# A change to a kernel

A Trainium2 kernel in raw Bass. Each change is traced through the code before it is run; then its result is given, and at the end why.

## The inputs

The reference program's inputs, by name, type and shape:

~~~text
x: float32 [32, 256, 512]
ctx_512: float32 [32, 256, 256]
L0_xattn_Wq: float32 [512, 512]
L0_xattn_bq: float32 [512]
L0_xattn_Wk: float32 [256, 512]
L0_xattn_bk: float32 [512]
L0_xattn_Wv: float32 [256, 512]
L0_xattn_bv: float32 [512]
L0_xattn_gamma: float32 [512]
L0_xattn_beta: float32 [512]
L1_xattn_Wq: float32 [512, 512]
L1_xattn_bq: float32 [512]
L1_xattn_Wk: float32 [256, 512]
L1_xattn_bk: float32 [512]
L1_xattn_Wv: float32 [256, 512]
L1_xattn_bv: float32 [512]
L1_xattn_Wo: float32 [512, 512]
L1_xattn_bo: float32 [512]
~~~

## The kernel

This version passes the check below. Parts that the changes do not touch are left out, as marked.

~~~python
from contextlib import ExitStack
import concourse.bass as bass
from concourse import mybir
F32 = mybir.dt.float32
F32R = mybir.dt.float32r
ALU = mybir.AluOpType
ACT = mybir.ActivationFunctionType
AX_X = mybir.AxisListType.X
P = 128
BANKS = 8
LOWEST = -3.4028235e38
EPS = 1e-6
FRONT = {"xT", "cT", "rb", "y", "s0", "rs", "wc", "pr"}
def tiles(name, n):
    return [(name, k) for k in range(n)]
STEADY = (tiles("xT", 4) + tiles("cT", 2) + tiles("y", 2) + tiles("nT", 4) + tiles("rb", 1) + tiles("s0", 2)
          + tiles("y1", 2) + [("wc", 0), ("rs", 0), ("wc", 1)] + tiles("s1", 2) + tiles("pr", 2) + tiles("pt", 2)
          + [("pr", 2), ("pc", 0), ("pr", 3), ("pc", 1)] + tiles("out", 4))
PREP0 = tiles("wqT0", 4) + tiles("wkT0", 2) + tiles("wqk0", 2) + tiles("u0", 1)
# ... lines 20 to 33 left out
BANK = place_banks()
def front_only(order):
    return [t for t in order if t[0] in FRONT]
def insert_after(order, tile, extra):
    at = order.index(tile) + 1
    return order[:at] + extra + order[at:]
FIRST = insert_after(insert_after(insert_after(front_only(STEADY), ("y", 1), PREP1A), ("s0", 1), PREP1B),
                     ("pr", 3), PREP1C)
FIRST = PREP0 + FIRST
LATE = (2, 3)
BANK["late", 2], BANK["late", 3] = 0, 1
BEFORE_LAST = [t for t in STEADY if t[0] != "out" or t[1] not in LATE]
LAST = insert_after([t for t in STEADY if t[0] not in FRONT], ("y1", 1), [("late", 2)])
LAST = insert_after(LAST, ("s1", 1), [("late", 3)])
class Iteration:
    def __init__(self, pairs, known, j=None):
        self.pairs, self.known, self.j = pairs, known, j
        self.front = j is not None or known < pairs
        self.back = j is not None or known > 0
        self.parity = known % 2
        self.before_last, self.last = j is None and known == pairs - 1, j is None and known == pairs
    def times(self, per, plus):
        return self.known * per + plus if self.j is None else self.j * (2 * per) + (self.known * per + plus)
# ... lines 57 to 62 stand in the diff
            return sum(1 for t in order[:end] if BANK[t] == b)
        if self.j is None and self.known == 0:
            return upto(FIRST, FIRST.index(tile) + 1)
        first, steady = upto(FIRST, len(FIRST)), upto(STEADY, len(STEADY))
        if self.last:
            before = first + (self.known - 2) * steady + upto(BEFORE_LAST, len(BEFORE_LAST))
            return before + upto(LAST, LAST.index(tile) + 1)
        return self.times(steady, first - steady + upto(STEADY, STEADY.index(tile) + 1))
def two_cross_attentions(nc, x, ctx, wq0, bq0, wk0, bk0, wv0, bv0, gamma, beta,
                         wq1, bq1, wk1, bk1, wv1, bv1, wo1, bo1, out):
    S, T, D = x.shape
    M, C = ctx.shape[1:]
    PAIRS = S // 2
    KD, KC = D // P, C // P
    J = 2 * T // P
    RT, RM = T // P, M // P
    SCALE = float(D) ** -0.5
    assert (T, M, D, C) == (256, 256, 512, 256) and wq0.shape == (D, D)
# ... lines 81 to 83 left out
    with ExitStack() as whole:
        def sb(name, shape, dt=F32, scope=whole):
            return scope.enter_context(nc.sbuf_tensor(name, shape, dt))
        def pair(name, shape, scope=whole):
            return sb(name + "_hi", shape, F32R, scope), sb(name + "_lo", shape, F32R, scope)
        def sem(name):
            return whole.enter_context(nc.semaphore(name))
        psum = [whole.enter_context(nc.psum_tensor(f"bank{b}", [P, 512], F32)) for b in range(BANKS)]
        ident = sb("ident", [P, P])
        ones_r = sb("ones_r", [P, P], F32R)
        WQK = [pair("wqk0", [P, KD, C]), pair("wqk1", [P, KD, C])]
        WV0 = pair("wv0", [P, KC, D])
        WVO = pair("wvo", [P, KC, D])
        terms = [sb("terms0", [P, KD + KC + 1]), sb("terms1", [P, KD + KC + 1])]
        ccol = [t[:, KD:KD + KC + 1] for t in terms]
        u_b = [sb("u0_b", [P, D]), sb("u1_b", [P, D])]
        bv0_b = sb("bv0_b", [P, D])
        gamma_b = sb("gamma_b", [P, D])
        beta_b = sb("beta_b", [P, D])
        gamma_col, bv1_col = sb("gamma_col", [P, KD]), sb("bv1_col", [P, KD])
# ... lines 104 to 109 stand in the diff
        N = sb("n", [P, J, D])
        rs = sb("rs", [P, J])
        prod = [sb("prod0", [P, D]), sb("prod1", [P, D])]
        bias2 = sb("bias2", [P, D])
        w_lo_sum = Y[1][:, 0, :]
        r0 = sb("r0", [P, J])
# ... lines 116 to 123 stand in the diff
        rstd = sb("rstd", [P, J])
        waited = sb("waited", [P, 2])
        minus_half = sb("minus_half", [P, J])
        CT_even, CN_even = pair("cT_even", [P, KC, J * P]), pair("cn_even", [P, J, C])
        with ExitStack() as stage0:
            wq0_sb = sb("wq0_sb", [P, KD, D], scope=stage0)
            wk0_sb = sb("wk0_sb", [P, KC, D], scope=stage0)
            wv0_sb = sb("wv0_sb", [P, KC, D], scope=stage0)
            wqT0 = sb("wqT0", [P, KD, D], scope=stage0)
            wkT0 = sb("wkT0", [P, KD, C], scope=stage0)
        CT_odd, CN_odd = pair("cT_odd", [P, KC, J * P]), pair("cn_odd", [P, J, C])
        W = pair("w", [P, 2, RM, T])
        WC = pair("wc", [P, 2, KC, T])
        CT, CN = [CT_even, CT_odd], [CN_even, CN_odd]
        with ExitStack() as stage1:
            wq1_sb = sb("wq1_sb", [P, KD, D], scope=stage1)
            wqT1 = sb("wqT1", [P, KD, D], scope=stage1)
            wk1_sb = sb("wk1_sb", [P, KC, D], scope=stage1)
            wkT1 = sb("wkT1", [P, KD, C], scope=stage1)
            wv1_sb = sb("wv1_sb", [P, KC, D], scope=stage1)
            wvT1 = sb("wvT1", [P, KD, C], scope=stage1)
            wo1_sb = sb("wo1_sb", [P, KD, D], scope=stage1)
            bo1_b = sb("bo1_b", [P, D], scope=stage1)
            bq0_b = sb("bq0_b", [P, D], scope=stage1)
            bk0_b = sb("bk0_b", [P, D], scope=stage1)
            bq1_b = sb("bq1_b", [P, D], scope=stage1)
            bk1_b = sb("bk1_b", [P, D], scope=stage1)
            betaq = sb("betaq", [P, KD], scope=stage1)
            dots = [sb(f"dots{n}", [P, KD + KC + 1], scope=stage1) for n in range(2)]
        NT = pair("nT", [P, KD, J * P])
        Y1 = pair("y1", [P, KC, J * P])
        PT = pair("pt", [P, 2, RM, T])
        PC = pair("pc", [P, 2, KC, T])
        E1 = sb("e1", [P, 2, RT, M])
        R = sb("r", [P, J, D])
        filled = [sem(f"filled{b}") for b in range(BANKS)]
        emptied = [sem(f"emptied{b}") for b in range(BANKS)]
        x_loaded = [sem("x_even_loaded"), sem("x_odd_loaded")]
        ctx_loaded = sem("ctx_loaded")
        last_stored = sem("last_stored")
        ROWS = 4
        rows_in_or_stored = sem("rows_in_or_stored")
        wq0_loaded = [sem(f"wq0_block{k}_loaded") for k in range(KD)]
        loaded = {n: sem(f"{n}_loaded") for n in
                  ("wk0", "wv0", "rows0", "rows1", "cols", "wq1", "wk1", "wv1", "wo1")}
        ident_ready, consts_ready, zeroed = sem("ident_ready"), sem("consts_ready"), sem("zeroed")
        wv0_hi, wv0_ready, gscale_ready = sem("wv0_rounded"), sem("wv0_ready"), sem("gscale_ready")
        dots_ready, u_ready, c_ready = sem("dots_ready"), sem("u_ready"), sem("c_ready")
        bvwo_ready, beta_added = sem("bvwo_ready"), sem("beta_added_to_bo")
        prep_hi = sem("prep_hi")
# ... lines 174 to 186 stand in the diff
            return psum[BANK[tile]]
        def wait_filled(eng, it, name, k=0):
            eng.wait_ge(filled[BANK[name, k]], it.fill((name, k)))
        def wait_emptied(eng, it, name, k=0):
            eng.wait_ge(emptied[BANK[name, k]], it.fill((name, k)))
        before_last = Iteration(PAIRS, PAIRS - 1)
        def residual_of(it):
            return XN[1 - before_last.parity] if it.last else R
        def run(eng, iteration):
            iteration(Iteration(PAIRS, 0))
            with eng.Fori(0, (PAIRS - 2) // 2) as j:
                iteration(Iteration(PAIRS, 1, j))
                iteration(Iteration(PAIRS, 2, j))
            iteration(Iteration(PAIRS, PAIRS - 1))
            iteration(Iteration(PAIRS, PAIRS))
        @block.sync
        def _(sp):
            def known_early(it, value):
                if it.j is not None:
# ... lines 206 to 213 left out
            sp.dma_start(wk0_sb[:], wk0.rearrange("(k p) e -> p k e", p=P)).then_inc(loaded["wk0"], 16)
            for t, v in ((bq0_b, bq0), (bk0_b, bk0)):
                sp.dma_start(t[:], v.partition_broadcast(P)).then_inc(loaded["rows0"], 16)
            sp.dma_start(XN[0][:], rows_of(x_rows, 0)).then_inc(x_loaded[0], 16)
            sp.dma_start(ctxn[:], rows_of(ctx_rows, 0)).then_inc(ctx_loaded, 16)
            sp.dma_start(wv0_sb[:], wv0.rearrange("(k p) e -> p k e", p=P)).then_inc(loaded["wv0"], 16)
            for t, v in ((bv0_b, bv0), (gamma_b, gamma), (beta_b, beta), (bo1_b, bo1)):
                sp.dma_start(t[:], v.partition_broadcast(P)).then_inc(rows_in_or_stored, 16)
            sp.dma_start(wq1_sb[:], wq1.rearrange("(k p) e -> p k e", p=P)).then_inc(loaded["wq1"], 16)
            for t, v in ((bq1_b, bq1), (bk1_b, bk1)):
                sp.dma_start(t[:], v.partition_broadcast(P)).then_inc(loaded["rows1"], 16)
            with nc.allow_non_contiguous_dma("two vectors, one element per partition"):
                for t, v in ((gamma_col, gamma), (bv1_col, bv1)):
                    sp.dma_start(t[:], by_partition(v)).then_inc(loaded["cols"], 16)
            sp.dma_start(wk1_sb[:], wk1.rearrange("(k p) e -> p k e", p=P)).then_inc(loaded["wk1"], 16)
# ... lines 229 to 236 stand in the diff
                if it.back and not it.last:
# ... lines 238 to 244 stand in the diff
                        .then_inc(x_loaded[1 - it.parity], 16)
                    sp.wait_ge(filled[BANK["cT", KC - 1]], cT_filled)
                    sp.wait_ge(cn_lo, cn_cut)
                    sp.dma_start(ctxn[:], rows_of(ctx_rows, upcoming)).then_inc(ctx_loaded, 16)
                if it.back and not it.before_last and not it.last:
                    for j in range(J):
                        sp.wait_ge(emptied[BANK["out", j]], out_made[j])
                    sp.dma_start(rows_of(out_rows, finished), R[:]).then_inc(rows_in_or_stored, 16)
                if it.last:
                    for j in range(J):
                        wait_emptied(sp, *((it, "late", j) if j in LATE else (before_last, "out", j)))
                    sp.dma_start(rows_of(out_rows, (PAIRS - 2) * J * P), R[:]).then_inc(rows_in_or_stored, 16)
                    for j in range(J):
                        wait_emptied(sp, it, "out", j)
                        start = ((PAIRS - 1) * J + j) * P
                        sp.dma_start(out_rows[start:start + P, :], residual_of(it)[:, j, :]).then_inc(last_stored, 16)
            run(sp, iteration)
            sp.wait_ge(rows_in_or_stored, 16 * (ROWS + PAIRS - 1))
            sp.wait_ge(last_stored, 16 * J)
        @block.tensor
        def _(pe):
            def begin(it, name, k=0):
                n = it.fill((name, k))
                if it.j is not None or n > 1:
                    pe.wait_ge(emptied[BANK[name, k]], n - 1)
                return at((name, k))
            def end(mm, name, k=0):
                mm.then_inc(filled[BANK[name, k]], 1)
# ... lines 273 to 306 left out
            def prepare0(it):
                pe.wait_ge(ident_ready, 2)
                for k in range(KD):
                    pe.wait_ge(wq0_loaded[k], 16)
                    for e in range(KD):
                        mm = pe.transpose(at(("wqT0", e))[:, k * P:(k + 1) * P], wq0_sb[:, k, e * P:(e + 1) * P],
# ... lines 313 to 318 left out
                spread(it, "u0", terms[0])
# ... lines 320 to 343 left out
            def transpose_inputs(it):
                xn = XN[it.parity]
                pe.wait_ge(x_loaded[it.parity], it.loads())
# ... lines 347 to 365 left out
            def spread_r0(it):
                pe.wait_ge(r0s_ready, it.times(1, 1))
                spread(it, "rb", r0s)
            def scores0(it):
                ct = CT[it.parity]
# ... lines 371 to 374 left out
                for b in range(2):
                    dst = begin(it, "s0", b)
                    for mt in range(RM):
                        m0 = b * M + mt * P
                        part = dst[:, mt * T:(mt + 1) * T]
                        terms = []
                        for c in range(KC):
                            terms += passes([h[:, c, m0:m0 + P] for h in ct],
                                            [h[:, c, b * T:(b + 1) * T] for h in Y])
                        mm = product(part, terms)
                    end(mm, "s0", b)
            def scores1(it):
                ct = CT[1 - it.parity]
                for c in range(KC):
                    wait_emptied(pe, it, "y1", c)
                for b in range(2):
                    dst = begin(it, "s1", b)
                    for tt in range(RT):
                        t0 = b * T + tt * P
# ... lines 394 to 398 left out
                    end(mm, "s1", b)
            def weigh(it, name, b, cn, probs):
                dst = begin(it, name, b)
                for ct in range(KC):
                    terms = []
                    for mt in range(RM):
                        terms += passes([h[:, b * RM + mt, ct * P:(ct + 1) * P] for h in cn],
                                        [h[:, b, mt, :] for h in probs])
                    mm = product(dst[:, ct * T:(ct + 1) * T], terms)
                end(mm, name, b)
            def weigh0(it, b):
                pe.wait_ge(w_lo, it.times(2 * RM, (b + 1) * RM))
                if b == 0:
                    pe.wait_ge(cn_lo, it.times(1, 1))
                weigh(it, "wc", b, CN[it.parity], W)
            def row_sums(it):
                pe.wait_ge(w_lo_added, it.times(1, 1))
                dst = begin(it, "rs")
                end(product(dst[:], [(ones_r[:], W[0][:, :, mt, :]) for mt in range(RM)] + [(ones_r[:], w_lo_sum)]),
                    "rs")
            def transpose_probs(it, b):
                wait_emptied(pe, it, "s1", b)
                transposes(it, "pt", b, [E1[:, b, tt, mt * P:(mt + 1) * P] for mt in range(RM) for tt in range(RT)])
            def apply(it, name, j, source, left, right):
                b, tt = divmod(j, RT)
# ... lines 424 to 430 left out
            def iteration(it):
                begin_it = it.j is None and it.known == 0
                if begin_it:
                    prepare0(it)
                if it.front:
                    transpose_inputs(it)
                    project(it, "y", "xT", WQK[0], XT)
                if begin_it:
                    prepare1a(it)
                if it.back:
                    transpose_n(it)
                if it.front:
                    spread_r0(it)
                    scores0(it)
                if begin_it:
                    prepare1b(it)
                if it.back:
# ... lines 448 to 450 left out
                if it.front:
# ... lines 452 to 454 left out
                if it.back:
# ... lines 456 to 458 left out
                if it.front:
                    if begin_it:
# ... lines 461 to 463 left out
                if it.back:
                    transpose_probs(it, 0)
                    transpose_probs(it, 1)
                for b in range(2):
                    if it.front:
                        apply(it, "pr", 2 + b, "wc", WC, WV0)
                    if it.back:
                        wait_emptied(pe, it, "pt", b)
                        weigh(it, "pc", b, CN[1 - it.parity], PT)
                if begin_it:
                    prepare1c(it)
                if it.back:
# ... lines 476 to 481 left out
        def _(act):
            def round_bank(it, name, k, dst, bias=None):
                wait_filled(act, it, name, k)
                if bias is not None:
                    i = act.activation(dst, at((name, k))[:], ACT.Identity, bias=bias)
                else:
                    i = act.activation(dst, at((name, k))[:], ACT.Copy)
                i.then_inc(hi[name] if name in hi else prep_hi, 1)
            def copy_bank(it, name, k, dst):
                wait_filled(act, it, name, k)
                act.activation(dst, at((name, k))[:], ACT.Copy).then_inc(emptied[BANK[name, k]], 1)
            def two(t, g):
                return t[:, 2 * g:2 * g + 2, :].rearrange("p k c -> p (k c)")
            def round_weights(it, L, k, scale):
                g, h = divmod(k, 2)
                wait_filled(act, it, f"wqk{L}", g)
                act.activation(WQK[L][0][:, k, :], at((f"wqk{L}", g))[:, h * C:(h + 1) * C], ACT.Copy,
                               scale=scale).then_inc(prep_hi, 1)
            def prepare0(it):
# ... lines 501 to 505 left out
                copy_bank(it, "u0", 0, u_b[0][:])
# ... lines 507 to 509 left out
                    copy_bank(it, "wqT1", e, wqT1[:, e, :])
                for g in range(2):
                    copy_bank(it, "wkT1", g, two(wkT1, g))
            def prepare1b(it):
                for g in range(2):
                    copy_bank(it, "wvT1", g, two(wvT1, g))
                act.wait_ge(gscale_ready, 1)
                for k in range(KD):
                    round_weights(it, 1, k, gscale[:, k:k + 1])
            def cut_v0(it):
                act.wait_ge(loaded["wv0"], 16)
                act.activation(WV0[0][:], wv0_sb[:], ACT.Copy).then_inc(wv0_hi, 1)
            def prepare1c(it):
                copy_bank(it, "u1", 0, u_b[1][:])
                act.wait_ge(c_ready, 2)
                for c in range(KC):
                    round_bank(it, "wvo", c, WVO[0][:, c, :])
            def softmax0(it):
                for b in range(2):
# ... lines 529 to 535 stand in the diff
                    act.wait_ge(rinv0_ready, it.times(2, b + 1))
                    for mt in range(RM):
                        q = b * RM + mt
                        act.activation(W[0][:, b, mt, :], E0[:, b, mt, :], ACT.Copy,
# ... lines 540 to 548 stand in the diff
            def bias_of_rows(it, j):
                wait_emptied(act, it, "rs")
                act.activation(bias[j], bv0_b[:], ACT.Copy, scale=rs[:, j:j + 1]).then_inc(bias_ready, 1)
            def row_terms(it, blocks):
                for j in blocks:
# ... lines 554 to 559 stand in the diff
                begin_it = it.j is None and it.known == 0
                if begin_it:
                    prepare0(it)
                if it.front:
                    for k in range(KD):
                        round_bank(it, "xT", k, XT[0][:, k, :])
                    for c in range(KC):
                        round_bank(it, "cT", c, CT[it.parity][0][:, c, :])
                    act.wait_ge(ctx_loaded, it.times(16, 16))
# ... lines 569 to 574 stand in the diff
                    prepare1a(it)
                if it.back:
                    for k in range(KD):
                        round_bank(it, "nT", k, NT[0][:, k, :])
# ... lines 579 to 591 stand in the diff
                    if begin_it:
                        act.wait_ge(rows_in_or_stored, 16 * ROWS)
                    for b in range(2):
                        round_bank(it, "wc", b, halves(WC[0], b))
                        bias_of_rows(it, b)
                    for j in range(2, J):
                        bias_of_rows(it, j)
                if it.back:
                    softmax1(it)
                if begin_it:
                    prepare1c(it)
                if it.back:
                    for b in range(2):
# ... lines 605 to 610 stand in the diff
            counted = {"prep": 0, "dots": 0}
            def low(it, name, k, dst, high, bias=None, per=0, back=0):
                dve.wait_ge(hi[name], it.times(per, k + 1 - back * per))
                src = at((name, k))[:]
                if bias is not None:
                    i = dve.scalar_tensor_tensor(dst, src, bias, high.bitcast(F32), ALU.add, ALU.subtract)
                else:
                    i = dve.tensor_tensor(dst, src, high.bitcast(F32), ALU.subtract)
                i.then_inc(emptied[BANK[name, k]], 1)
            def low_weights(it, name, k, parts, bank_parts, scales):
                counted["prep"] += len(parts)
                dve.wait_ge(prep_hi, counted["prep"])
                for (high, lo), src, scale in zip(parts, bank_parts, scales):
                    i = dve.scalar_tensor_tensor(lo, src, scale, high.bitcast(F32), ALU.mult, ALU.subtract)
                i.then_inc(emptied[BANK[name, k]], 1)
            def low_wqk(it, L, scale_of):
                for g in range(KD // 2):
                    bank = at((f"wqk{L}", g))
# ... lines 629 to 631 left out
            def dot(dst, a, b):
# ... lines 633 to 636 left out
                i = dve.tensor_tensor_reduce(N[:, n % J, :], a, b, 1.0, 0.0, ALU.mult, ALU.add, dst)
# ... lines 638 to 643 left out
            def wk_bq(L, wk, bq, bk):
# ... lines 645 to 648 left out
                dve.tensor_scalar(ccol[L], dots[L][:, KD:], SCALE, None, ALU.mult).then_inc(c_ready, 1)
            def prepare0(it):
                for e in (1, 3):
                    wait_filled(dve, it, "wqT0", e)
                    dve.tensor_copy(wqT0[:, e, :], at(("wqT0", e))[:]).then_inc(emptied[BANK["wqT0", e]], 1)
                wait_filled(dve, it, "wkT0", 1)
                dve.tensor_copy(wkT0[:, 2:4, :].rearrange("p k c -> p (k c)"), at(("wkT0", 1))[:])\
                   .then_inc(emptied[BANK["wkT0", 1]], 1)
# ... lines 657 to 663 left out
                dve.tensor_scalar(terms[0][:, :KD], dots[0][:, :KD], SCALE, None, ALU.mult).then_inc(u_ready, 1)
                low_wqk(it, 0, lambda k: SCALE)
            def prepare1a(it):
                dve.wait_ge(loaded["cols"], 16 * 2)
                dve.tensor_scalar(gscale[:], gamma_col[:], SCALE, None, ALU.mult).then_inc(gscale_ready, 1)
                dve.wait_ge(rows_in_or_stored, 16 * ROWS)
                dve.tensor_tensor(bo1_b[:], bo1_b[:], beta_b[:], ALU.add).then_inc(beta_added, 1)
            def cut_v0(it):
                dve.wait_ge(wv0_hi, 1)
                dve.tensor_tensor(WV0[1][:], wv0_sb[:], WV0[0][:].bitcast(F32), ALU.subtract).then_inc(wv0_ready, 1)
            def row_terms1(it):
# ... lines 675 to 679 left out
                dve.tensor_tensor(terms[1][:, :KD], dots[1][:, :KD], gscale[:], ALU.mult).then_inc(u_ready, 1)
                wait_filled(dve, it, "q1")
                dve.tensor_tensor(bq1_b[:], at(("q1", 0))[:], bq1_b[:], ALU.add).then_inc(emptied[BANK["q1", 0]], 1)
            def beta_wq1(it):
                dve.wait_ge(rows_in_or_stored, 16 * ROWS)
                for e in range(KD):
                    wait_emptied(dve, it, "wqT1", e)
                    dot(betaq[:, e:e + 1], wqT1[:, e, :], beta_b[:])
                dots_done()
            def prepare1b(it):
                low_wqk(it, 1, lambda k: gscale[:, k:k + 1])
            def column_terms1(it):
                wait_emptied(dve, it, "q1")
                dve.wait_ge(loaded["wk1"], 16)
                wk_bq(1, wk1_sb, bq1_b, bk1_b)
            def finish_beta(it):
                dve.wait_ge(beta_added, 1)
                wait_filled(dve, it, "bo1")
                dve.tensor_tensor(beta_b[:], at(("bo1", 0))[:], bo1_b[:], ALU.add)\
                   .then_inc(emptied[BANK["bo1", 0]], 1)
# ... lines 700 to 715 stand in the diff
                    if b == 0:
                        wait_emptied(dve, it, "rb")
                    wait_filled(dve, it, "s0", b)
                    dve.memset(waited[:, b:b + 1], 0.0)
# ... lines 720 to 746 stand in the diff
                    q = slice(b * RM, (b + 1) * RM)
                    dve.reciprocal(rinv0[:, q], sum0[:, q]).then_inc(rinv0_ready, 1)
                for b in range(2):
                    for mt in range(RM):
                        q = b * RM + mt
                        dve.wait_ge(hi["w"], it.times(2 * RM, q + 1))
                        dve.scalar_tensor_tensor(W[1][:, b, mt, :], E0[:, b, mt, :], rinv0[:, q:q + 1],
                                                 W[0][:, b, mt, :].bitcast(F32), ALU.mult, ALU.subtract)\
                           .then_inc(w_lo, 1)
            def output(it, j, name="out", pair_of=None):
                wait_filled(dve, it, name, j)
                dve.wait_ge(resid_ready, (pair_of or it).times(J, j + 1 - J))
                r = residual_of(pair_of or it)
                dve.scalar_tensor_tensor(r[:, j, :], at((name, j))[:], rinv1[:, j:j + 1], r[:, j, :],
                                         ALU.mult, ALU.add).then_inc(emptied[BANK[name, j]], 1)
            def norm_and_output(it):
                xn = XN[it.parity]
                def add(j):
                    wait_filled(dve, it, "pr", j)
                    dve.wait_ge(x_biased, it.times(J, j + 1))
                    dve.tensor_tensor(xn[:, j, :], at(("pr", j))[:], xn[:, j, :], ALU.add)\
                       .then_inc(emptied[BANK["pr", j]], 1)
# ... lines 769 to 771 left out
                def aggregate(b):
                    for j in range(b * RT, (b + 1) * RT):
                        dve.bn_aggr(mv[:, j, :], stats[:, j, :]).then_inc(mv_ready, 1)
                    dve.wait_ge(mv_ready, it.times(J, (b + 1) * RT))
                    q = slice(b * RT, (b + 1) * RT)
                    dve.tensor_scalar(var_eps[:, q], mv[:, q, 1], EPS, None, ALU.add).then_inc(var_ready, 1)
                def normalise(j):
                    dve.wait_ge(rstd_ready, it.times(2, j // RT + 1))
                    dve.tensor_scalar(N[:, j, :], xn[:, j, :], mv[:, j, 0:1], rstd[:, j:j + 1], ALU.subtract,
                                      ALU.mult).then_inc(n_ready, 1)
                def cut_pc(b):
                    low(it, "pc", b, halves(PC[1], b), halves(PC[0], b), per=2, back=1)
                def cut_pt(b):
                    low(it, "pt", b, halves(PT[1], b), halves(PT[0], b), per=2, back=1)
                if it.front:
                    add(0)
                    statistics(0)
                    add(1)
                if it.back:
                    cut_pt(0)
                    cut_pt(1)
                if it.front:
                    statistics(1)
                if it.back:
                    wait_emptied(dve, it, "s1", 1)
                    if it.last:
                        wait_emptied(dve, it, "late", 3)
                    dve.reciprocal(rinv1[:], sum1[:]).then_inc(rinv1_ready, 1)
                if it.front:
                    dve.wait_ge(stats_ready, it.times(J, RT))
                    add(2)
                    aggregate(0)
                    statistics(2)
                if it.back:
                    cut_pc(0)
                if it.front:
                    if it.back:
# ... lines 809 to 812 left out
                    add(3)
# ... lines 814 to 817 left out
                if it.back:
# ... lines 819 to 822 left out
                if it.back:
                    dve.wait_ge(rinv1_ready, it.times(1, 0))
                    output(it, 0)
                    if it.front and not it.before_last:
                        dve.wait_ge(stats_ready, it.times(J, J))
                    output(it, 1)
                if it.front and not it.before_last:
                    if not it.back:
                        dve.wait_ge(stats_ready, it.times(J, J))
                    aggregate(1)
                    if not it.back:
                        finish_beta(it)
                if it.back and not it.before_last:
                    output(it, 2)
                if it.front and not it.before_last:
                    normalise(2)
                    normalise(3)
                if it.back and not it.before_last:
                    output(it, 3)
            def halves(t, b):
                return t[:, b].rearrange("p k t -> p (k t)")
            def iteration(it):
                begin_it = it.j is None and it.known == 0
                if begin_it:
                    prepare0(it)
                if it.front:
                    for k in range(KD):
# ... lines 850 to 856 stand in the diff
                    prepare1a(it)
                    cut_v0(it)
                if it.back:
                    for k in range(KD):
                        low(it, "nT", k, NT[1][:, k, :], NT[0][:, k, :], per=KD, back=1)
                if it.front:
                    maxima0(it)
                if begin_it:
                    beta_wq1(it)
                if it.front:
                    normalise0(it)
                if begin_it:
                    row_terms1(it)
                if it.back:
                    for c in range(KC):
                        low(it, "y1", c, Y1[1][:, c, :], Y1[0][:, c, :], bias=ccol[1][:, c:c + 1], per=KC, back=1)
                if it.front:
                    wait_filled(dve, it, "rs")
                    for j in range(J):
                        q = slice(j * P, (j + 1) * P)
                        i = dve.tensor_tensor_reduce(halves(E0, 0)[:, q], at(("rs", 0))[:, q], ident[:], 1.0, 0.0,
                                                     ALU.mult, ALU.add, rs[:, j:j + 1])
                    i.then_inc(emptied[BANK["rs", 0]], 1)
                    for b in range(2):
                        low(it, "wc", b, halves(WC[1], b), halves(WC[0], b), per=2)
                if begin_it:
# ... lines 883 to 886 left out
                if it.back:
# ... lines 888 to 891 left out
                if begin_it:
# ... lines 893 to 895 left out
        def _(pool):
# ... lines 897 to 903 left out
            def cut_ctx(it):
                pool.wait_ge(hi["cn"], it.times(1, 1))
                pool.tensor_tensor(CN[it.parity][1][:], ctxn[:], CN[it.parity][0][:].bitcast(F32), ALU.subtract)\
                    .then_inc(cn_lo, 1)
            def bv_wo():
                pool.wait_ge(loaded["wo1"], 16)
                pool.wait_ge(loaded["cols"], 16 * 2)
                pool.wait_ge(u_ready, 2)
                pool.tensor_tensor(wq1_sb[:], wo1_sb[:], bv1_col[:].unsqueeze(2).to_broadcast([P, KD, D]), ALU.mult)\
                    .then_inc(bvwo_ready, 1)
                for half in (2, 1):
                    pool.wait_ge(bvwo_ready, 3 - half)
                    pool.tensor_tensor(wq1_sb[:, 0:half, :], wq1_sb[:, 0:half, :], wq1_sb[:, half:2 * half, :],
                                       ALU.add).then_inc(bvwo_ready, 1)
            def rstds(it):
                for b in range(2):
                    pool.wait_ge(var_ready, it.times(2, b + 1))
                    q = slice(b * RT, (b + 1) * RT)
                    pool.tensor_tensor(rstd[:, q], var_eps[:, q], minus_half[:, q], ALU.pow).then_inc(rstd_ready, 1)
            def row_products(it, blocks):
                for j in blocks:
                    pool.wait_ge(n_ready, it.times(J, j + 1 - J))
# ... lines 926 to 931 stand in the diff
                                   W[1][:, :, 1, :].bitcast(F32), ALU.add).then_inc(w_lo_added, 1)
            def add_bias(it):
                xn = XN[it.parity]
                for j in range(J):
                    pool.wait_ge(bias_ready, it.times(J, j + 1))
                    pool.tensor_tensor(xn[:, j, :], bias[j], xn[:, j, :], ALU.add).then_inc(x_biased, 1)
            def scale_n(it):
                if not it.last:
                    pool.wait_ge(rows_in_or_stored, it.times(16, 16 * (ROWS - 1)))
                r = residual_of(it)
                for j in range(J):
                    pool.wait_ge(n_ready, it.times(J, j + 1 - J))
                    pool.tensor_tensor(r[:, j, :], N[:, j, :], gamma_b[:], ALU.mult).then_inc(scaled_ready, 1)
            def add_beta(it, blocks):
                r = residual_of(it)
                for j in blocks:
# ... lines 948 to 962 stand in the diff
                    add_beta(it, (0, 1))
                if it.j is None and it.known == 0:
                    bv_wo()
                if it.front:
                    add_bias(it)
                if it.back:
                    add_beta(it, (2, 3))
                if it.front:
                    rstds(it)
            def guarded(it):
                if it.j is None and it.known == 0:
                    iteration(it)
                    wait_emptied(pool, it, "u1")
                    wait_emptied(pool, it, "bo1")
                else:
# ... lines 978 to 997 left out
~~~

## The check

Each version is built for the chip and then run in the instruction-level simulator with its race detector on. The run must end, and the outputs must be finite and agree with the reference within bounds. A version can fail by a data race, a semaphore race, a deadlock, NaN or inf, wrong values, a read of memory that it has not written, or a refusal by the build. The simulator fills memory that was never written with NaN and refuses most reads of bytes that still belong to an earlier tile.

## Change 1, to the kernel above

~~~diff
--- before.py
+++ after.py
@@ -57,6 +57,12 @@
     def loads(self):
         n = 16 * (self.known // 2 + 1)
         return n if self.j is None else self.j * 16 + n
+    def next_loads(self):
+        n = 16 * ((self.known + 1) // 2 + 1)
+        return n if self.j is None else self.j * 16 + n
+    @property
+    def more(self):
+        return self.j is not None or self.known < self.pairs - 1
     def fill(self, tile):
         b = BANK[tile]
         def upto(order, end):
@@ -104,6 +110,8 @@
         gscale = sb("gscale", [P, KD])
         XN = [sb("x_even", [P, J, D]), sb("x_odd", [P, J, D])]
         ctxn = sb("ctxn", [P, J, C])
+        with ExitStack() as between_projections:
+            xprod = sb("xprod", [P, J, D], scope=between_projections)
         XT = pair("xT", [P, KD, J * P])
         Y = pair("y", [P, KC, J * P])
         E0 = sb("e0", [P, 2, RM, T])
@@ -116,8 +124,8 @@
         r0s = sb("r0s", [P, J])
         RB = sb("rb", [P, J * P])
         bias = [prod[0][:], prod[1][:], bias2[:], RB[:]]
-        mx0, neg0, sum0, rinv0 = (sb(n, [P, J]) for n in ("mx0", "neg0", "sum0", "rinv0"))
-        r1, mx1, top1, neg1, sum1, rinv1 = (sb(n, [P, J]) for n in ("r1", "mx1", "top1", "neg1", "sum1", "rinv1"))
+        neg0, sum0, rinv0 = (sb(n, [P, J]) for n in ("neg0", "sum0", "rinv0"))
+        r1, r1s, negmx1, neg1, sum1, rinv1 = (sb(n, [P, J]) for n in ("r1", "r1s", "negmx1", "neg1", "sum1", "rinv1"))
         stats = sb("stats", [P, J, 6])
         mv = sb("mv", [P, J, 2])
         var_eps = sb("var_eps", [P, J])
@@ -174,13 +182,13 @@
         hi = {n: sem(f"{n}_hi_ready") for n in ("xT", "cT", "cn", "y", "w", "wc", "nT", "y1", "pt", "pc")}
         cn_lo, w_lo, w_lo_added = sem("cn_lo_ready"), sem("w_lo_ready"), sem("w_lo_added")
         r0_ready, r0s_ready, exp0_ready = sem("r0_ready"), sem("r0s_ready"), sem("exp0_ready")
-        mx0_ready, neg0_ready, rinv0_ready = sem("mx0_ready"), sem("neg0_ready"), sem("rinv0_ready")
+        xprod_ready, r1s_ready = sem("xprod_ready"), sem("r1s_ready")
+        neg0_ready, rinv0_ready = sem("neg0_ready"), sem("rinv0_ready")
         bias_ready, x_biased = sem("bias_ready"), sem("x_biased")
         stats_ready, mv_ready = sem("stats_ready"), sem("mv_ready")
         var_ready, rstd_ready, n_ready = sem("var_ready"), sem("rstd_ready"), sem("n_ready")
         prod_ready, r1_ready = sem("prod_ready"), sem("r1_ready")
-        mx1_ready, top1_ready, neg1_ready, rinv1_ready = (sem("mx1_ready"), sem("top1_ready"),
-                                                          sem("neg1_ready"), sem("rinv1_ready"))
+        negmx1_ready, neg1_ready, rinv1_ready = sem("negmx1_ready"), sem("neg1_ready"), sem("rinv1_ready")
         scaled_ready, resid_ready = sem("scaled_ready"), sem("resid_ready")
         block = whole.enter_context(nc.Block())
         def at(tile):
@@ -229,8 +237,7 @@
             sp.dma_start(wv1_sb[:], wv1.rearrange("(k p) e -> p k e", p=P)).then_inc(loaded["wv1"], 16)
             sp.dma_start(wo1_sb[:], wo1.rearrange("(k p) e -> p k e", p=P)).then_inc(loaded["wo1"], 16)
             def iteration(it):
-                more = it.j is not None or it.known < PAIRS - 1
-                if more:
+                if it.more:
                     upcoming = known_early(it, it.times(J * P, J * P))
                     cT_filled = known_early(it, it.fill(("cT", KC - 1)))
                     cn_cut = known_early(it, it.times(1, 1))
@@ -238,7 +245,7 @@
                     finished = known_early(it, it.times(J * P, -J * P))
                     n_made = known_early(it, it.times(J, 0))
                     out_made = [known_early(it, it.fill(("out", j))) for j in range(J)]
-                if more:
+                if it.more:
                     if it.back:
                         sp.wait_ge(n_ready, n_made)
                     sp.dma_start(XN[1 - it.parity][:], rows_of(x_rows, upcoming))\
@@ -529,7 +536,9 @@
                     act.wait_ge(neg0_ready, it.times(2, b + 1))
                     for mt in range(RM):
                         q = b * RM + mt
-                        e = act.activation(E0[:, b, mt, :], E0[:, b, mt, :], ACT.Exp,
+                        if mt == RM - 1:
+                            wait_emptied(act, it, "s0", b)
+                        e = act.activation(E0[:, b, mt, :], E0[:, b, mt, :], ACT.Exp, scale=-1.0,
                                            bias=neg0[:, q:q + 1], accum_out=sum0[:, q:q + 1])
                     e.then_inc(exp0_ready, 1)
                 for b in range(2):
@@ -540,9 +549,9 @@
                                        scale=rinv0[:, q:q + 1]).then_inc(hi["w"], 1)
             def softmax1(it):
                 for b in range(2):
-                    act.wait_ge(neg1_ready, it.times(2, b - 1))
                     for tt in range(RT):
                         q = b * RT + tt
+                        act.wait_ge(neg1_ready, it.times(J, q + 1 - J))
                         e = act.activation(E1[:, b, tt, :], at(("s1", b))[:, tt * M:(tt + 1) * M], ACT.Exp,
                                            bias=neg1[:, q:q + 1], accum_out=sum1[:, q:q + 1])
                     e.then_inc(emptied[BANK["s1", b]], 1)
@@ -554,6 +563,16 @@
                     act.wait_ge(prod_ready, it.times(J, j + 1 - J))
                     act.activation(prod[j % 2][:], prod[j % 2][:], ACT.Copy,
                                    accum_out=r1[:, j:j + 1]).then_inc(r1_ready, 1)
+            def shifted_row_terms(it):
+                act.wait_ge(r1_ready, it.times(J, 0))
+                act.activation(r1s[:], r1[:], ACT.Identity, bias=ccol[1][:, KC:KC + 1]).then_inc(r1s_ready, 1)
+            def next_row_terms0(it):
+                for j in range(J):
+                    act.wait_ge(xprod_ready, it.times(J, j + 1))
+                    act.activation(xprod[:, j, :], xprod[:, j, :], ACT.Copy,
+                                   accum_out=r0[:, j:j + 1]).then_inc(r0_ready, 1)
+                act.wait_ge(r0_ready, it.times(J, 2 * J))
+                act.activation(r0s[:], r0[:], ACT.Identity, bias=ccol[0][:, KC:KC + 1]).then_inc(r0s_ready, 1)
             def halves(t, b):
                 return t[:, b].rearrange("p k t -> p (k t)")
             def iteration(it):
@@ -569,6 +588,9 @@
                     act.activation(CN[it.parity][0][:], ctxn[:], ACT.Copy).then_inc(hi["cn"], 1)
                     if begin_it:
                         cut_v0(it)
+                if it.back:
+                    row_terms(it, (0, 1))
+                if it.front:
                     for c in range(KC):
                         round_bank(it, "y", c, Y[0][:, c, :], bias=ccol[0][:, c:c + 1])
                 if begin_it:
@@ -579,13 +601,13 @@
                 if it.front:
                     copy_bank(it, "rb", 0, RB[:])
                 if it.back:
-                    row_terms(it, (0, 1))
+                    row_terms(it, (2, 3))
+                    shifted_row_terms(it)
                 if it.front:
                     softmax0(it)
                 if begin_it:
                     prepare1b(it)
                 if it.back:
-                    row_terms(it, (2, 3))
                     for c in range(KC):
                         round_bank(it, "y1", c, Y1[0][:, c, :], bias=ccol[1][:, c:c + 1])
                 if it.front:
@@ -605,6 +627,8 @@
                         round_bank(it, "pt", b, halves(PT[0], b))
                     for b in range(2):
                         round_bank(it, "pc", b, halves(PC[0], b))
+                if it.more:
+                    next_row_terms0(it)
             run(act, iteration)
         @block.vector
         def _(dve):
@@ -700,16 +724,15 @@
             def prepare1c(it):
                 for c in range(KC):
                     low_weights(it, "wvo", c, [[h[:, c, :] for h in WVO]], [at(("wvo", c))[:]], [1.0])
-            def row_terms0(it):
-                dve.wait_ge(x_loaded[it.parity], it.loads())
-                if it.j is None and it.known == 0:
-                    wait_emptied(dve, it, "u0")
+            def first_row_terms0():
+                dve.wait_ge(x_loaded[0], 16)
+                wait_emptied(dve, Iteration(PAIRS, 0), "u0")
                 for j in range(J):
-                    if it.j is not None or it.known or j:
-                        dve.wait_ge(r0_ready, it.times(J, j))
-                    dve.tensor_tensor_reduce(RB[:], XN[it.parity][:, j, :], u_b[0][:], 1.0, 0.0, ALU.mult,
+                    if j:
+                        dve.wait_ge(r0_ready, j)
+                    dve.tensor_tensor_reduce(RB[:], XN[0][:, j, :], u_b[0][:], 1.0, 0.0, ALU.mult,
                                              ALU.add, r0[:, j:j + 1]).then_inc(r0_ready, 1)
-                dve.wait_ge(r0_ready, it.times(J, J))
+                dve.wait_ge(r0_ready, J)
                 dve.tensor_scalar(r0s[:], r0[:], ccol[0][:, KC:KC + 1], None, ALU.add).then_inc(r0s_ready, 1)
             def maxima0(it):
                 for b in range(2):
@@ -720,27 +743,20 @@
                     for mt in range(RM):
                         q = b * RM + mt
                         i = dve.tensor_tensor_reduce(E0[:, b, mt, :], at(("s0", b))[:, mt * T:(mt + 1) * T],
-                                                     RB[:, b * T:(b + 1) * T], 1.0, LOWEST, ALU.add, ALU.max,
-                                                     mx0[:, q:q + 1])
-                        i.then_inc(*((emptied[BANK["s0", b]], 1) if mt == RM - 1 else (mx0_ready, 1)))
-                    dve.wait_ge(mx0_ready, it.times(2, b + 1))
-                    wait_emptied(dve, it, "s0", b)
-                    q = slice(b * RM, (b + 1) * RM)
-                    dve.tensor_scalar(neg0[:, q], mx0[:, q], -1.0, None, ALU.mult).then_inc(neg0_ready, 1)
+                                                     RB[:, b * T:(b + 1) * T], -1.0, -LOWEST, ALU.add, ALU.min,
+                                                     neg0[:, q:q + 1])
+                        i.then_inc(*((emptied[BANK["s0", b]], 1) if mt == RM - 1 else (neg0_ready, 1)))
             def maxima1(it):
-                s = ccol[1][:, KC:KC + 1]
-                dve.wait_ge(r1_ready, it.times(J, 0))
+                dve.wait_ge(r1s_ready, it.times(1, 0))
                 for b in range(2):
                     wait_filled(dve, it, "s1", b)
                     q = slice(b * RT, (b + 1) * RT)
-                    dve.tensor_reduce(mx1[:, q], at(("s1", b))[:].rearrange("p (t m) -> p t m", t=RT), AX_X,
-                                      ALU.max).then_inc(mx1_ready, 1)
-                    dve.wait_ge(mx1_ready, it.times(2, b - 1))
-                    dve.scalar_tensor_tensor(top1[:, q], r1[:, q], s, mx1[:, q], ALU.add, ALU.add)\
-                       .then_inc(top1_ready, 1)
-                    dve.wait_ge(top1_ready, it.times(2, b - 1))
-                    dve.scalar_tensor_tensor(neg1[:, q], r1[:, q], s, top1[:, q], ALU.add, ALU.subtract)\
-                       .then_inc(neg1_ready, 1)
+                    dve.tensor_reduce(negmx1[:, q], at(("s1", b))[:].rearrange("p (t m) -> p t m", t=RT), AX_X,
+                                      ALU.max, negate=True).then_inc(negmx1_ready, 1)
+                    dve.wait_ge(negmx1_ready, it.times(2, b - 1))
+                    for q in range(b * RT, (b + 1) * RT):
+                        dve.tensor_scalar(neg1[:, q:q + 1], negmx1[:, q:q + 1], r1s[:, q:q + 1], r1s[:, q:q + 1],
+                                          ALU.subtract, ALU.add).then_inc(neg1_ready, 1)
             def normalise0(it):
                 for b in range(2):
                     dve.wait_ge(exp0_ready, it.times(2, b + 1))
@@ -850,7 +866,8 @@
                         low(it, "xT", k, XT[1][:, k, :], XT[0][:, k, :], per=KD)
                     for c in range(KC):
                         low(it, "cT", c, CT[it.parity][1][:, c, :], CT[it.parity][0][:, c, :], per=KC)
-                    row_terms0(it)
+                    if begin_it:
+                        first_row_terms0()
                     for c in range(KC):
                         low(it, "y", c, Y[1][:, c, :], Y[0][:, c, :], bias=ccol[0][:, c:c + 1], per=KC)
                 if begin_it:
@@ -926,6 +943,14 @@
                     if j >= 2:
                         pool.wait_ge(r1_ready, it.times(J, j - 1 - J))
                     pool.tensor_tensor(prod[j % 2][:], N[:, j, :], u_b[1][:], ALU.mult).then_inc(prod_ready, 1)
+            def next_column_products(it):
+                if it.j is None and it.known == 0:
+                    wait_emptied(pool, it, "u0")
+                wait_filled(pool, it, "y", KC - 1)
+                pool.wait_ge(x_loaded[1 - it.parity], it.next_loads())
+                for j in range(J):
+                    pool.tensor_tensor(xprod[:, j, :], XN[1 - it.parity][:, j, :], u_b[0][:], ALU.mult)\
+                        .then_inc(xprod_ready, 1)
             def add_w_lo(it):
                 pool.wait_ge(w_lo, it.times(2 * RM, 2 * RM))
                 pool.tensor_tensor(w_lo_sum.rearrange("p (b t) -> p b t", b=2), W[1][:, :, 0, :].bitcast(F32),
@@ -948,15 +973,15 @@
                     pool.wait_ge(scaled_ready, it.times(J, j + 1 - J))
                     pool.tensor_tensor(r[:, j, :], r[:, j, :], beta_b[:], ALU.add).then_inc(resid_ready, 1)
             def iteration(it):
+                if it.back:
+                    row_products(it, (0, 1))
                 if it.front:
                     cut_ctx(it)
                 if it.back:
-                    row_products(it, (0, 1))
-                    if it.front:
-                        scale_n(it)
                     row_products(it, (2, 3))
-                    if not it.front:
-                        scale_n(it)
+                    scale_n(it)
+                if it.more:
+                    next_column_products(it)
                 if it.front:
                     add_w_lo(it)
                 if it.back:
~~~

### Trace

1. The hunks in order:
 - `next_loads` and `more` are new.
 - `xprod` [P, 4, 512] is placed in a scope closed at once, just before `XT`.
 - `mx0`, `mx1`, `top1` go; `r1s`, `negmx1` come.
 - Semaphores: `xprod_ready`, `r1s_ready` and `negmx1_ready` are in; `mx0_ready`, `mx1_ready` and `top1_ready` are out.
 - SP uses `it.more`.
 - ACT: Exp gets `scale=-1.0` and a wait on bank s0; `softmax1` waits per block; `shifted_row_terms` and `next_row_terms0` are new; `row_terms` moves earlier.
 - DVE: `row_terms0` runs only once; `maxima0` and `maxima1` are rewritten.
 - Pool: `next_column_products` is new; `row_products` and `scale_n` are reordered.

2. Space. `xprod` is 4*512*4 = 8192 bytes per partition. Its scope closes before `XT`, and `xT_hi` is [P, 4, 512] of four bytes, also 8192. So `xprod` lies exactly on `XT[0]` and the peak does not grow. The small tiles fall by one and the semaphore count is level.

3. Does Pool overwrite `XT[0]` while it is still needed? Its readers are DVE's `low(it, "xT", ...)` and PE's `project(it, "y", "xT", ...)`. Pool runs `wait_filled(pool, it, "y", KC - 1)`, the second y tile. The Trainium skill states that matmuls complete in program order, so both y products are done. They consume the low parts, which DVE writes in the same instruction that reads `XT[0]`; project's own wait stands in a left-out line that the change does not touch. Pool's write comes after these.

4. In the other direction, ACT rewrites `XT[0]` in trip k+1 through `round_bank(it, "xT", ...)`. ACT has by then run all four `xprod` activations behind `xprod_ready >= 4k + j + 1`, and waited on `r0_ready` for their completion. Pool's write of trip k+1 needs y of k+1, which needs that rounding. The alias is ordered both ways.

5. `x_loaded` counts. Trip 0: 16*((0+1)//2+1) = 16 on odd, pair 1's first load. Known 1, j=0: 32 on even, pair 2, the second even load. Known 2, j=0: 16*(3//2+1) = 32 on odd, pair 3. Each j adds 16. Trip PAIRS-1 has `more` false, and so does the last. SP's load of pair k+1 waits on `n_ready >= 4k`, made in trip k-1, and stands behind SP's earlier waits, which also ask for nothing later than trip k-1, so Pool's wait in trip k cannot close a circle through SP.

6. Does anyone write `XN[1 - parity]` during Pool's read? `add_bias` writes `XN[it.parity]`; `scale_n` uses XN only in the last trip, where no product runs. The next load into that buffer waits for that pair's `n_ready`, which follows `x_biased` from Pool, later than the product. Closed.

7. `r0_ready`. DVE makes 4 in trip 0 and waits at 1..4. ACT adds 4 per trip and waits for `it.times(4, 8)`: trip 0 for 8, trip 1 for 12, equal to 4 + 4(k+1). Could ACT's increments meet DVE's early waits? Pool may start as soon as y is filled, before DVE finishes its r0 work. But ACT reaches `next_row_terms0` only after `softmax0`, which needs `neg0_ready`, later on DVE. Thus no mixing. `r0s_ready` reaches 1 from DVE, 2 at the end of trip 0, and PE asks for k+1. ACT rewrites `r0s` after its own `copy_bank(it, "rb", ...)` of that trip, so PE has read it.

8. After trip 0, `RB` loses its DVE scratch write, and with it a link. ACT's rb copy in trip k must follow Pool's `add_bias` read of `bias[3]` in trip k-1. DVE's `add(3)` waits `x_biased`; DVE's next xT lows follow it; PE's y and rb follow those; ACT waits on rb filled. The link survives by this longer path.

9. `maxima0`. With RM = 2, mt=0 increments `neg0_ready`, mt=1 increments `emptied` of s0. That is 2 per trip, against `it.times(2, b + 1)`. ACT's mt=0 Exp needs the first half of E0 and one neg0 column; before mt=1 it runs `wait_emptied(act, it, "s0", b)`. Each half has its own cover. E0 becomes -(s+rb), the min starting at 3.4e38 is minus the maximum, and exp(-E0 + neg0) is exp(s+rb-max), provided the -1.0 multiplies the sum; the Trainium skill does not say. The min and the negated Exp both match that reading. The tensor inputs are one PSUM and one SBUF, legal as before.

10. `maxima1`. `negmx1_ready >= 2k + b - 1`: trip 1 gives 1, then 2. Per column, (negmx1 - r1s) + r1s equals the old (r1+s) - ((r1+s)+mx1), rounding alike. `neg1_ready` rises 4 per trip; ACT waits 4k + q - 3, in trip 1 the values 1..4. ACT opens bank s1,b only after DVE's reduce of that bank has been waited for, so no bank meeting. The two pointer scalars are both fp32. `negate=True` is an argument no printed line uses elsewhere; nothing printed refuses it.

11. `r1s`. ACT waits `r1_ready >= 4k` after all four blocks; DVE waits `r1s_ready >= k`. ACT overwrites `r1s` in trip k+1 after its `softmax1` waited for every `neg1`, so DVE's reads are done. `ccol[1]` is visible to ACT through `act.wait_ge(c_ready, 2)` in `prepare1c`.

12. Moved Pool work. Products 0,1 write `prod`, which also holds bias rows 0,1. DVE's `n_ready` for those blocks follows `x_biased`, so Pool's `add_bias` reads are over. Products 2,3 wait for ACT's `row_terms(0, 1)`, now after `hi["cn"]`. ACT's earlier needs there are Pool's products 0,1, which Pool now issues first. Had `cut_ctx` stayed ahead, it also would only need `hi["cn"]`. No cycle. In the last trip the same pairs run with no front, also in matching order.

13. First use: `u_b[0]` is covered for Pool by `wait_emptied(pool, it, "u0")`; all of `xprod` is written before ACT reads block j. `scale_n` keeps its store wait and still precedes `add_beta`.

14. The riskiest new access is Pool's write of `xprod` over `XT[0]`, closed by `wait_filled(pool, it, "y", KC - 1)`. The remaining doubts are the scale convention of the reduce and `negate`, neither shown faulty. The forecast is a pass.

Verdict before the run: it passes the check (chance of passing: 83 in 100).

### Result

The version passed the check. It also gave the right result on a Trainium2 chip.

## Why change 1 passed

A near version deadlocked:

~~~text
DeadlockException: Deadlock detected!
simulate(): machine quiescent with 20 timeline(s) still parked — deadlock:
  core 0 I-1715: parked on SemWait { wait: SyncWait { sync_type: semaphore, id: 112, ant_name: Some("emptied4"), wait_mode: sem_ge_imm, wait_value: Some(4), wait_reg: None }, receive_overhead_ns: 4 }
  core 0 I-2251: parked on SemWait { wait: SyncWait { sync_type: semaphore, id: 161, ant_name: Some("exp0_ready"), wait_mode: sem_ge_imm, wait_value: Some(1), wait_reg: None }, receive_overhead_ns: 7 }
[cut]
~~~

From that version to this one:

~~~diff
--- before.py
+++ after.py
@@ -534,8 +534,9 @@
             def softmax0(it):
                 for b in range(2):
-                    wait_emptied(act, it, "s0", b)
+                    act.wait_ge(neg0_ready, it.times(2, b + 1))
                     for mt in range(RM):
                         q = b * RM + mt
-                        act.wait_ge(neg0_ready, it.times(2 * RM, q + 1))
+                        if mt == RM - 1:
+                            wait_emptied(act, it, "s0", b)
                         e = act.activation(E0[:, b, mt, :], E0[:, b, mt, :], ACT.Exp, scale=-1.0,
                                            bias=neg0[:, q:q + 1], accum_out=sum0[:, q:q + 1])
@@ -745,5 +746,5 @@
                                                      RB[:, b * T:(b + 1) * T], -1.0, -LOWEST, ALU.add, ALU.min,
                                                      neg0[:, q:q + 1])
-                        i.then_inc(neg0_ready, 1)
+                        i.then_inc(*((emptied[BANK["s0", b]], 1) if mt == RM - 1 else (neg0_ready, 1)))
             def maxima1(it):
                 dve.wait_ge(r1s_ready, it.times(1, 0))
~~~

The riskiest place is the s0 hand-over, where E0 is rewritten in place while the PSUM bank is released. With RM = 2, `i.then_inc(*((emptied[BANK["s0", b]], 1) if mt == RM - 1 else (neg0_ready, 1)))` gives each half one signal. mt = 0 raises `neg0_ready`, 2 per trip, met by `it.times(2, b + 1)`. mt = 1 raises `emptied`, which ACT awaits under `if mt == RM - 1:` before the second Exp.

In the near version both passes did `i.then_inc(neg0_ready, 1)`, so no printed line released a bank after its s0 tile. ACT still opened with `wait_emptied(act, it, "s0", b)`. The message shows a wait on `emptied4` at 4, likely this one, since the bank map is left out. With no Exp, `exp0_ready` stays below 1, and that second parked wait fits DVE's `normalise0`. The rule is from the code: a count that a wait asks for must be incremented by some instruction.

The other risk, `xprod` over `XT[0]`, is held by `wait_filled(pool, it, "y", KC - 1)` in one direction. In the other it is held by ACT's `r0_ready` wait before it rounds xT again.

The trace in hindsight. The forecast was right. Step 9 decided it: it gave each half of E0 its own signal, one `neg0_ready` and one `emptied` per bank. The near version also signalled each half, but through `neg0_ready` twice, and lacked the `emptied` increment. Steps 3 and 4 closed the alias.

One sentence of step 13 says too much: when ACT reads block j, its `xprod_ready` wait covers the blocks up to j, not all of `xprod`. That is enough, since ACT reads only block j. Recounted: 8192 bytes; `r0_ready` 8 then 12; `x_loaded` 16, 32, 32; `negmx1_ready` 1, 2; `neg1_ready` 1 to 4.

Step 3 leaned on `project`'s left-out wait, and step 2 assumed that the closed scope's bytes go to `XT`. Step 9's reading of -1.0 as multiplying the sum, and step 10's `negate=True`, were open; the pass and the right result on the chip settle both.

To carry over. When a change moves a bank's release and a readiness signal onto different trips of one loop, count for each semaphore which instruction still increments it, and match that with every wait that remains.
